# Prologue computation of the neighbour score vector s2: moved from PE transposes and matmuls to VectorE multiply-and-sum, with the surrounding prologue steps reordered

A Trainium2 kernel in raw Bass, reviewed for correctness before it was run.

## The reference

~~~python
import numpy as np
import jax
import jax.numpy as jnp
def _softmax(x, axis=-1):
    return jax.nn.softmax(x, axis=axis)
def _gelu(x):
    return jax.nn.gelu(x, approximate=True)
def _silu(x):
    return jax.nn.silu(x)
def _sigmoid(x):
    return jax.nn.sigmoid(x)
def _layernorm(x, axis=-1, eps=1e-05):
    m = jnp.mean(x, axis=axis, keepdims=True)
    v = jnp.var(x, axis=axis, keepdims=True)
    return (x - m) / jnp.sqrt(v + eps)
def _scatter_add(tgt, idx, src, axis=0):
    return tgt.at[idx].add(src)
def _segment_sum(src, seg, n):
    return jax.ops.segment_sum(src, seg, n)
kernel_name = 'mk_adj_ffn_d1_adj_r2_12a894'
def setup_inputs(seed: int=0):
    np.random.seed(seed)
    _w = jnp.asarray
    def _rec_inputs():
        import jax
        import jax.numpy as jnp
        _gk = jax.random.key(seed)
        x = -0.0005207 + 1.001 * jax.random.normal(jax.random.fold_in(_gk, 1), (4096, 128), jnp.float32)
        _a = jax.random.bernoulli(jax.random.fold_in(_gk, 2), 0.00195312, (4096, 4096))
        _af = _a.astype(jnp.float32)
        adj = _af
        return (x, adj)
    x, adj = _rec_inputs()
    def _L0_gnn_setup():
        import jax, jax.numpy as jnp
        import numpy as np
        N, M, D = (4096, 4096, 128)
        GAMMA = 0.1
        NEG = -9000000000000000.0
        XAVIER_GAIN = 1.414
        key = jax.random.key(seed)
        k1, k2, k3, k4, k5 = jax.random.split(key, 5)
        input1 = jax.random.normal(k1, (N, D), dtype=jnp.float32)
        input2 = jax.random.normal(k2, (M, D), dtype=jnp.float32)
        adj = (jax.random.uniform(k3, (N, M)) < 0.004).astype(jnp.float32)
        std = XAVIER_GAIN * float(np.sqrt(2.0 / (D + 1)))
        a1 = jax.random.normal(k4, (D, 1), dtype=jnp.float32) * std
        a2 = jax.random.normal(k5, (D, 1), dtype=jnp.float32) * std
        return {'input1': input1, 'input2': input2, 'adj': adj, 'a1': a1, 'a2': a2}
    _L0_gnn_all = _L0_gnn_setup()
    _L0_gnn_in = {k: v for k, v in _L0_gnn_all.items() if k in ('input2', 'a1', 'a2')}
    del _L0_gnn_all
    def _L0_ffn_setup():
        import jax, jax.numpy as jnp
        import numpy as np
        IN_CH = 128
        OUT_CH = 128
        key = jax.random.key(seed)
        kx, kw, kb = jax.random.split(key, 3)
        x = jax.random.normal(kx, (8, 2048, IN_CH), dtype=jnp.float32)
        bound = 1.0 / np.sqrt(IN_CH)
        weight = jax.random.uniform(kw, (OUT_CH, IN_CH), dtype=jnp.float32, minval=-bound, maxval=bound)
        bias = jax.random.uniform(kb, (OUT_CH,), dtype=jnp.float32, minval=-bound, maxval=bound)
        return {'x': x, 'weight': weight, 'bias': bias}
    _L0_ffn_all = _L0_ffn_setup()
    _L0_ffn_in = {k: v for k, v in _L0_ffn_all.items() if k in ('weight', 'bias')}
    del _L0_ffn_all
    return {'x': x, 'adj': adj, 'L0_gnn_input2': _L0_gnn_in['input2'], 'L0_gnn_a1': _L0_gnn_in['a1'], 'L0_gnn_a2': _L0_gnn_in['a2'], 'L0_ffn_weight': _L0_ffn_in['weight'], 'L0_ffn_bias': _L0_ffn_in['bias']}
def reference(x, adj, L0_gnn_input2, L0_gnn_a1, L0_gnn_a2, L0_ffn_weight, L0_ffn_bias):
    import jax
    import jax.numpy as jnp
    def _L0_gnn_ref(input1, input2, adj, a1, a2):
        import jax, jax.numpy as jnp
        import numpy as np
        N, M, D = (4096, 4096, 128)
        GAMMA = 0.1
        NEG = -9000000000000000.0
        XAVIER_GAIN = 1.414
        e = input1 @ a1 + (input2 @ a2).T
        e = jnp.where(e > 0, e, 0.2 * e)
        att = jnp.where(adj > 0, e, NEG)
        att = jax.nn.softmax(att, axis=1)
        deg = jnp.sum(adj, axis=1, keepdims=True)
        att = att * deg
        att = GAMMA * att + (1.0 - GAMMA) * adj
        return att @ input2
    def _L0_ffn_ref(x, weight, bias):
        import jax, jax.numpy as jnp
        import numpy as np
        IN_CH = 128
        OUT_CH = 128
        return jnp.einsum('bsi,oi->bso', x, weight) + bias
    x = x + _L0_gnn_ref(_layernorm(x, axis=-1), L0_gnn_input2, adj, L0_gnn_a1, L0_gnn_a2)
    x = x + _L0_ffn_ref(_layernorm(x, axis=-1)[None], L0_ffn_weight, L0_ffn_bias)[0]
    return x
_drawn_inputs = setup_inputs
def setup_inputs(seed=0):
    import zlib
    import numpy as np
    out = dict(_drawn_inputs(seed))
    spreads = {}
    factors = {'L0_ffn_bias': 3.466}
    for name, (base, spread) in spreads.items():
        noise = np.random.default_rng([zlib.crc32(name.encode()), seed]).standard_normal(out[name].shape)
        drawn = base * np.exp(spread * noise) if base else spread * noise
        out[name] = jnp.asarray(drawn.astype(out[name].dtype))
    for name, factor in factors.items():
        out[name] = (out[name] * factor).astype(out[name].dtype)
    return out
~~~

## The kernel before

This version passed the check below.

~~~python
from contextlib import ExitStack
from math import log
import concourse.bass as bass
from concourse import mybir
ALU = mybir.AluOpType
ACT = mybir.ActivationFunctionType
AX = mybir.AxisListType
F32 = mybir.dt.float32
F16 = mybir.dt.float16
BF16 = mybir.dt.bfloat16
P = 128
N, M, D = 4096, 4096, 128
TILES = 2
CHUNK = TILES * P
CHUNKS = N // CHUNK
JT = M // P
QUARTERS = 4
QJ = JT // QUARTERS
RJ = 6
SJ = QJ - RJ
WC = D + 1
EPS = 1e-5
SLOPE = 0.2
GAMMA = 0.1
WSCALE = 4096.0
LOSCALE = 2048.0
STEEP = -1e30
TINY = 1e-30
EPI = 7
PRE = 7
def gnn_ffn(nc, x, adj, in2, a1, a2, w_t, bias, s1_rows, out):
    with ExitStack() as ctx:
        def sb(name, shape, dt):
            return ctx.enter_context(nc.sbuf_tensor(name, shape, dt))
        def ps(name, shape, dt):
            return ctx.enter_context(nc.psum_tensor(name, shape, dt))
        def sem(name):
            return ctx.enter_context(nc.semaphore(name))
        stage = sb("stage", [P, QUARTERS, QJ * CHUNK], F32)
        adj_b = [sb(f"adj_b{b}", [P, JT, CHUNK], BF16) for b in range(2)]
        plus = [sb(f"plus{b}", [P, JT, CHUNK], BF16) for b in range(2)]
        minus = [sb(f"minus{b}", [P, JT, CHUNK], BF16) for b in range(2)]
        steep = sb("steep", [P, 2, RJ, CHUNK], BF16)
        w_y = sb("w_y", [P, JT, 2, WC], F16)
        w_u = sb("w_u", [P, JT, 2, WC], F16)
        w_v = sb("w_v", [P, JT, 2, WC], F16)
        in2_f = plus[1][:, :, :].rearrange("p a b -> p (a b)").bitcast(F32).rearrange(
            "p (t d) -> p t d", d=D)
        scratch = minus[1][:, :, :].rearrange("p a b -> p (a b)").bitcast(F32)
        val = [scratch[:, b * QJ * WC:(b + 1) * QJ * WC].rearrange("p (t d) -> p t d", d=WC)
               for b in range(2)]
        in2_t = plus[0][:, :, :].rearrange("p a b -> p (a b)").bitcast(F32)
        a1_bc = sb("a1_bc", [P, D], F32)
        a2_col = sb("a2_col", [P, 1], F32)
        bias_bc = sb("bias_bc", [P, D], F32)
        wt_sb = sb("wt_sb", [P, D], F32)
        ident = sb("ident", [P, P], F32)
        ones = sb("ones", [P, P], F32)
        neg_half = sb("neg_half", [P, TILES], F32)
        junk = sb("junk", [P, TILES, D], F32)
        s2 = sb("s2", [P, JT], F32)
        neg_s2 = sb("neg_s2", [P, JT], F32)
        steep_s2 = sb("steep_s2", [P, JT], F32)
        s2_max = sb("s2_max", [P, 1], F32)
        top = sb("top", [P, 1], F32)
        g_col = sb("g_col", [P, 1], F32)
        bd_arg = sb("bd_arg", [P, 2, JT], F32)
        bd = sb("bd", [P, 2, JT], F32)
        x_pre = [sb(f"x_pre{b}", [P, TILES, D], F32) for b in range(2)]
        x_res = [sb(f"x_res{b}", [P, TILES, D], F32) for b in range(2)]
        pre_st = sb("pre_st", [P, TILES, 6], F32)
        pre_mv = sb("pre_mv", [P, TILES, 2], F32)
        pre_dot = [sb(f"pre_dot{b}", [P, TILES], F32) for b in range(2)]
        pre_var = sb("pre_var", [P, TILES], F32)
        pre_rstd = [sb(f"pre_rstd{b}", [P, TILES], F32) for b in range(2)]
        pre_s1 = [sb(f"pre_s1_{b}", [P, TILES], F32) for b in range(2)]
        pre_h = sb("pre_h", [P, TILES], F32)
        ac_arg = [sb(f"ac_arg{b}", [P, 3, TILES], F32) for b in range(2)]
        ac = [sb(f"ac{b}", [P, 3, TILES], F32) for b in range(2)]
        s1_bc = [sb(f"s1_bc{b}", [P, CHUNK], F32) for b in range(2)]
        num = [sb(f"num{t}", [P, WC], F32) for t in range(TILES)]
        num2 = [sb(f"num2_{t}", [P, WC], F32) for t in range(TILES)]
        lin = [sb(f"lin{t}", [P, D], F32) for t in range(TILES)]
        lin2 = [sb(f"lin2_{t}", [P, D], F32) for t in range(TILES)]
        zc = [sb(f"zc{t}", [P, 3], F32) for t in range(TILES)]
        deg = [sb(f"deg{t}", [P, 1], F32) for t in range(TILES)]
        x1 = [sb(f"x1_{b}", [P, TILES, D], F32) for b in range(2)]
        post_st = sb("post_st", [P, TILES, 6], F32)
        post_mv = sb("post_mv", [P, TILES, 2], F32)
        post_var = sb("post_var", [P, TILES], F32)
        post_rstd = sb("post_rstd", [P, TILES], F32)
        xn = sb("xn", [P, TILES, D], F32)
        xn_t = sb("xn_t", [P, TILES * P], F32)
        x1_bias = sb("x1_bias", [P, TILES, D], F32)
        o_buf = [sb(f"o_buf{b}", [P, TILES * D], F32) for b in range(2)]
        acc_y = [ps(f"acc_y{t}", [P, 512], F32) for t in range(TILES)]
        acc_u = [ps(f"acc_u{t}", [P, 512], F32) for t in range(TILES)]
        acc_v = [ps(f"acc_v{t}", [P, 512], F32) for t in range(TILES)]
        turned = ps("turned", [P, 512], F32)
        small = ps("small", [P, 512], F32)
        xnt_ps = turned[:, 0:CHUNK]
        ffn_ps = small[:, 0:CHUNK]
        in2_t_ps = [acc_u[0], acc_u[1]]
        s2_ps = acc_v[0][:, 0:JT]
        g_ps = acc_v[1][:, 0:P]
        g_bc_ps = acc_v[1][:, P:P + 1]
        in2_landed = [sem(f"in2_landed{q}") for q in range(QUARTERS)]
        a2_landed = sem("a2_landed")
        a1_landed = sem("a1_landed")
        ffn_w_landed = sem("ffn_w_landed")
        adj_landed = [sem(f"adj_landed{q}") for q in range(QUARTERS)]
        xpre_landed = [sem(f"xpre_landed{b}") for b in range(2)]
        xres_landed = [sem(f"xres_landed{b}") for b in range(2)]
        out_stored = [sem(f"out_stored{b}") for b in range(2)]
        s1_stored = [sem(f"s1_stored{b}") for b in range(2)]
        s1_landed = [sem(f"s1_landed{b}") for b in range(2)]
        consts_ready = sem("consts_ready")
        ident_zeroed = sem("ident_zeroed")
        waits_apart = sem("waits_apart")
        wy_high = sem("wy_high")
        wy_ready = sem("wy_ready")
        in2_turned = sem("in2_turned")
        in2_t_ready = sem("in2_t_ready")
        s2_done = sem("s2_done")
        s2_ready = sem("s2_ready")
        s2_signs = sem("s2_signs")
        smax_ready = sem("smax_ready")
        smax_turned = sem("smax_turned")
        top_ready = sem("top_ready")
        top_spread = sem("top_spread")
        g_ready = sem("g_ready")
        bd_arg_ready = sem("bd_arg_ready")
        bd_ready = sem("bd_ready")
        val_ready = sem("val_ready")
        uv_high = sem("uv_high")
        u_low = sem("u_low")
        v_low = sem("v_low")
        pre_stats = sem("pre_stats")
        pre_moments = sem("pre_moments")
        pre_pool = sem("pre_pool")
        pre_scaled = sem("pre_scaled")
        ac_ready = sem("ac_ready")
        cast_done = sem("cast_done")
        steep_done = sem("steep_done")
        plus_ready = sem("plus_ready")
        minus_ready = sem("minus_ready")
        tile_done = sem("tile_done")
        num_ready = sem("num_ready")
        epi_step = sem("epi_step")
        y_done = sem("y_done")
        lin_step = sem("lin_step")
        y_left = sem("y_left")
        tile_left = sem("tile_left")
        post_stats = sem("post_stats")
        post_moments = sem("post_moments")
        post_pool = sem("post_pool")
        xn_ready = sem("xn_ready")
        xn_turned = sem("xn_turned")
        xnt_ready = sem("xnt_ready")
        ffn_done = sem("ffn_done")
        x1b_ready = sem("x1b_ready")
        out_ready = sem("out_ready")
        def cols(tile):
            return slice(tile * P, (tile + 1) * P)
        def run_slots(eng, slot):
            for c in range(4):
                slot(c, c % 2)
            with eng.Fori(2, CHUNKS // 2 - 1) as pair:
                slot(2 * pair, 0)
                slot(2 * pair + 1, 1)
            slot(CHUNKS - 2, 0)
            slot(CHUNKS - 1, 1)
        def landed(n, b):
            return 16 * (n // 2 + 1) if isinstance(n, int) else 8 * (n - b) + 16
        def inner(c):
            return not isinstance(c, int) or c >= 1
        def ahead(c, k):
            return not isinstance(c, int) or c + k < CHUNKS
        def wait_apart(eng, signal, value):
            eng.wait_ge(signal, value)
            eng.sem_inc(waits_apart)
        block = ctx.enter_context(nc.Block())
        @block.sync
        def _(sp):
            def load_adj(n, q):
                sp.dma_start(stage[:, q, :], adj[n, q]).then_inc(adj_landed[q], 16)
            def store_s1(n, b):
                sp.wait_ge(pre_pool, PRE * n + 3)
                sp.dma_start(s1_rows[n].rearrange("(t p) -> p t", p=P), pre_s1[b][:, :],
                             allow_slow_non_contiguous=True).then_inc(s1_stored[b], 16)
            def spread_s1(n, b):
                sp.wait_ge(s1_stored[b], landed(n, b))
                if not isinstance(n, int) or n >= 2:
                    sp.wait_ge(steep_done, 4 * n - 4)
                    sp.wait_ge(plus_ready, 4 * n - 4)
                sp.dma_start(s1_bc[b][:, :], s1_rows[n].partition_broadcast(P)).then_inc(s1_landed[b], 16)
            sp.dma_start(a2_col[:, :], a2.rearrange("(p o) -> p o", o=1)).then_inc(a2_landed, 16)
            for q in range(QUARTERS):
                sp.dma_start(in2_f[:, q * QJ:(q + 1) * QJ, :], in2[:, q]).then_inc(in2_landed[q], 16)
            sp.dma_start(a1_bc[:, :], a1.partition_broadcast(P)).then_inc(a1_landed, 16)
            for b in range(2):
                sp.dma_start(x_pre[b][:, :, :], x[b]).then_inc(xpre_landed[b], 16)
            load_adj(0, 0)
            load_adj(0, 1)
            store_s1(0, 0)
            load_adj(0, 2)
            spread_s1(0, 0)
            load_adj(0, 3)
            sp.dma_start(x_res[0][:, :, :], x[0]).then_inc(xres_landed[0], 16)
            store_s1(1, 1)
            sp.dma_start(wt_sb[:, :], w_t).then_inc(ffn_w_landed, 16)
            sp.dma_start(bias_bc[:, :], bias.partition_broadcast(P)).then_inc(ffn_w_landed, 16)
            spread_s1(1, 1)
            for q in range(QUARTERS):
                sp.wait_ge(cast_done, q + 1)
                load_adj(1, q)
            def slot(c, b):
                if ahead(c, 2):
                    sp.wait_ge(pre_scaled, c + 1)
                    sp.dma_start(x_pre[b][:, :, :], x[c + 2]).then_inc(xpre_landed[b], 16)
                if ahead(c, 1):
                    if inner(c):
                        sp.wait_ge(y_left, 2 * c)
                    sp.dma_start(x_res[1 - b][:, :, :], x[c + 1]).then_inc(xres_landed[1 - b], 16)
                if ahead(c, 2):
                    for q in range(QUARTERS):
                        sp.wait_ge(cast_done, 4 * c + 5 + q)
                        load_adj(c + 2, q)
                        if q == 1:
                            store_s1(c + 2, b)
                        if q == 2:
                            spread_s1(c + 2, b)
                if inner(c):
                    sp.wait_ge(out_ready, c)
                    sp.dma_start(out[c - 1], o_buf[1 - b][:, :]).then_inc(out_stored[1 - b], 16)
            run_slots(sp, slot)
            last = (CHUNKS - 1) % 2
            sp.wait_ge(out_ready, CHUNKS)
            sp.dma_start(out[CHUNKS - 1], o_buf[last][:, :]).then_inc(out_stored[last], 16)
            for b in range(2):
                sp.wait_ge(out_stored[b], 16 * CHUNKS // 2)
        @block.gpsimd
        def _(pool):
            nc.gpsimd.memset(ident[:, :], 0.0).then_inc(ident_zeroed, 1)
            nc.gpsimd.memset(ones[:, :], 1.0)
            nc.gpsimd.memset(neg_half[:, :], -0.5)
            pool.wait_ge(ident_zeroed, 1)
            nc.gpsimd.affine_select(out=ident[:, :], in_=ident[:, :], compare_op=ALU.not_equal, fill=1.0,
                                    base=0, pattern=[[-1, P]], channel_multiplier=1).then_inc(consts_ready, 1)
            def scales(n, b, first):
                wait_apart(pool, pre_moments, TILES * (n + 1))
                nc.gpsimd.tensor_scalar(pre_var[:, :], pre_mv[:, :, 1], EPS, None,
                                        ALU.add).then_inc(pre_pool, 1)
                pool.wait_ge(pre_pool, PRE * n + 1)
                nc.gpsimd.tensor_tensor(pre_rstd[b][:, :], pre_var[:, :], neg_half[:, :],
                                        ALU.pow).then_inc(pre_pool, 1)
                pool.wait_ge(pre_pool, PRE * n + 2)
                pool.wait_ge(pre_scaled, n + 1)
                if not isinstance(n, int) or n >= 2:
                    pool.wait_ge(ac_ready, n - 1)
                    pool.wait_ge(s1_stored[b], landed(n, b) - 16)
                nc.gpsimd.tensor_tensor(pre_s1[b][:, :], pre_dot[b][:, :], pre_rstd[b][:, :],
                                        ALU.mult).then_inc(pre_pool, 1)
                wait_apart(pool, pre_pool, PRE * n + 3)
                if first:
                    pool.wait_ge(g_ready, 1)
                nc.gpsimd.tensor_scalar(pre_h[:, :], pre_s1[b][:, :], g_col[:, 0:1], None,
                                        ALU.add).then_inc(pre_pool, 1)
                wait_apart(pool, pre_pool, PRE * n + 4)
                nc.gpsimd.tensor_scalar(ac_arg[b][:, 0, :], pre_h[:, :], 1.0 - SLOPE, 0.0,
                                        ALU.mult, ALU.min).then_inc(pre_pool, 1)
                nc.gpsimd.tensor_scalar(ac_arg[b][:, 2, :], pre_h[:, :], SLOPE - 1.0, 0.0,
                                        ALU.mult, ALU.min).then_inc(pre_pool, 1)
                wait_apart(pool, pre_pool, PRE * n + 6)
                nc.gpsimd.tensor_scalar(ac_arg[b][:, 1, :], ac_arg[b][:, 0, :], -log(LOSCALE), None,
                                        ALU.add).then_inc(pre_pool, 1)
            def post(n, b):
                wait_apart(pool, post_moments, TILES * (n + 1))
                nc.gpsimd.tensor_scalar(post_var[:, :], post_mv[:, :, 1], EPS, None,
                                        ALU.add).then_inc(post_pool, 1)
                pool.wait_ge(post_pool, 2 * n + 1)
                nc.gpsimd.tensor_tensor(post_rstd[:, :], post_var[:, :], neg_half[:, :],
                                        ALU.pow).then_inc(post_pool, 1)
                if not inner(n):
                    pool.wait_ge(ffn_w_landed, 32)
                else:
                    pool.wait_ge(out_ready, n)
                for t in range(TILES):
                    last_add = nc.gpsimd.tensor_tensor(x1_bias[:, t, :], x1[b][:, t, :], bias_bc[:, :], ALU.add)
                last_add.then_inc(x1b_ready, 1)
            scales(0, 0, True)
            scales(1, 1, False)
            def slot(c, b):
                if inner(c):
                    post(c - 1, 1 - b)
                if ahead(c, 2):
                    scales(c + 2, b, False)
            run_slots(pool, slot)
            post(CHUNKS - 1, (CHUNKS - 1) % 2)
        @block.scalar
        def _(act):
            def cast(n, q, b):
                act.wait_ge(adj_landed[q], 16 * (n + 1))
                if not isinstance(n, int) or n >= 2:
                    act.wait_ge(y_done, 2 * n - 2)
                    act.wait_ge(minus_ready, 4 * n - 4)
                nc.scalar.activation(adj_b[b][:, q * QJ:(q + 1) * QJ, :], stage[:, q, :], ACT.Copy)\
                    .then_inc(cast_done, 1)
            def sign_tests(n, q, b):
                h = q % 2
                if q >= 2 or not isinstance(n, int) or n >= 1:
                    act.wait_ge(plus_ready, 4 * n + q - 1)
                for k in range(RJ):
                    jt = q * QJ + SJ + k
                    ins = nc.scalar.activation(steep[:, h, k, :], s1_bc[b][:, :], ACT.Relu,
                                               bias=steep_s2[:, jt:jt + 1], scale=STEEP)
                ins.then_inc(steep_done, 1)
            def exps(n, b):
                act.wait_ge(pre_pool, PRE * (n + 1))
                if not isinstance(n, int) or n >= 2:
                    act.wait_ge(tile_left, 2 * n - 2)
                nc.scalar.activation(ac[b][:, :, :], ac_arg[b][:, :, :], ACT.Exp).then_inc(ac_ready, 1)
            def numerator(n, t, b):
                act.wait_ge(tile_done, 2 * n + t + 1)
                act.wait_ge(ac_ready, n + 1)
                nc.scalar.activation(num[t][:, :], acc_u[t][:, 0:WC], ACT.Copy,
                                     scale=ac[b][:, 0, t:t + 1]).then_inc(num_ready, 1)
            def copy_turned(n):
                act.wait_ge(xn_turned, n + 1)
                if inner(n):
                    act.wait_ge(ffn_done, n)
                nc.scalar.activation(xn_t[:, :], xnt_ps, ACT.Copy).then_inc(xnt_ready, 1)
            for q in range(QUARTERS):
                act.wait_ge(in2_landed[q], 16)
                nc.scalar.activation(w_y[:, q * QJ:(q + 1) * QJ, 0, 0:D], in2_f[:, q * QJ:(q + 1) * QJ, :],
                                     ACT.Copy, scale=WSCALE).then_inc(wy_high, 1)
                for k in range(2 * q, 2 * q + 2):
                    act.wait_ge(in2_turned, k + 1)
                    nc.scalar.activation(in2_t[:, k * 512:(k + 1) * 512], in2_t_ps[k % 2][:, :],
                                         ACT.Copy).then_inc(in2_t_ready, 1)
            act.wait_ge(bd_arg_ready, 2)
            nc.scalar.activation(bd[:, :, :], bd_arg[:, :, :], ACT.Exp).then_inc(bd_ready, 1)
            act.wait_ge(s2_signs, 2)
            for q in range(QUARTERS):
                act.wait_ge(val_ready, 2 * q + 2)
                nc.scalar.activation(w_u[:, q * QJ:(q + 1) * QJ, 0, :], val[q % 2], ACT.Copy,
                                     scale=1.0 / LOSCALE).then_inc(uv_high, 1)
                cast(0, q, 0)
            act.wait_ge(s1_landed[0], 16)
            for q in range(QUARTERS):
                sign_tests(0, q, 0)
            for q in range(QUARTERS):
                act.wait_ge(val_ready, 2 * (QUARTERS + q) + 2)
                nc.scalar.activation(w_v[:, q * QJ:(q + 1) * QJ, 0, :], val[q % 2], ACT.Copy).then_inc(uv_high, 1)
                cast(1, q, 1)
            exps(0, 0)
            def slot(c, b):
                def prepare(q):
                    if ahead(c, 1):
                        if q == 0:
                            act.wait_ge(s1_landed[1 - b], landed(c + 1, 1 - b))
                        if inner(c):
                            cast(c + 1, q, 1 - b)
                        sign_tests(c + 1, q, 1 - b)
                prepare(0)
                prepare(1)
                numerator(c, 0, b)
                prepare(2)
                if inner(c):
                    copy_turned(c - 1)
                prepare(3)
                if ahead(c, 1):
                    exps(c + 1, 1 - b)
                numerator(c, 1, b)
            run_slots(act, slot)
            copy_turned(CHUNKS - 1)
        @block.tensor
        def _(pe):
            def turn(n):
                pe.wait_ge(xn_ready, n + 1)
                if inner(n):
                    pe.wait_ge(xnt_ready, n)
                for t in range(TILES):
                    ins = nc.tensor.transpose(xnt_ps[:, cols(t)], xn[:, t, :], ident[:, :])
                ins.then_inc(xn_turned, 1)
            def linear(n):
                pe.wait_ge(xnt_ready, n + 1)
                if inner(n):
                    pe.wait_ge(out_ready, n)
                for t in range(TILES):
                    ins = nc.tensor.matmul(ffn_ps[:, cols(t)], xn_t[:, cols(t)], wt_sb[:, :],
                                           start=True, stop=True)
                ins.then_inc(ffn_done, 1)
            def product(acc, left, right, t, ready, c, weights):
                for q in range(QUARTERS):
                    if t == 0:
                        pe.wait_ge(ready, 4 * c + q + 1)
                        if not inner(c):
                            pe.wait_ge(weights, q + 1)
                    for jt in range(q * QJ, (q + 1) * QJ):
                        ins = nc.tensor.matmul(acc[:, 0:2 * WC], left[:, jt, cols(t)],
                                               right[:, jt, :, :].rearrange("p a b -> p (a b)"),
                                               start=(jt == 0), stop=(jt == JT - 1))
                return ins
            pe.wait_ge(consts_ready, 1)
            for k in range(JT // 4):
                pe.wait_ge(in2_landed[k // 2], 16)
                if k >= 2:
                    pe.wait_ge(in2_t_ready, k - 1)
                for i in range(4):
                    ins = nc.tensor.transpose(in2_t_ps[k % 2][:, cols(i)], in2_f[:, 4 * k + i, :], ident[:, :])
                ins.then_inc(in2_turned, 1)
            pe.wait_ge(a2_landed, 16)
            for jt in range(JT):
                if jt % 4 == 0:
                    pe.wait_ge(in2_t_ready, jt // 4 + 1)
                ins = nc.tensor.matmul(s2_ps[:, jt:jt + 1], in2_t[:, cols(jt)], a2_col[:, :],
                                       start=True, stop=True)
            ins.then_inc(s2_done, 1)
            pe.wait_ge(smax_ready, 1)
            nc.tensor.transpose(g_ps[0:1, :], s2_max[:, :], ident[:, :]).then_inc(smax_turned, 1)
            pe.wait_ge(top_ready, 1)
            nc.tensor.matmul(g_bc_ps, ones[0:1, :], top[0:1, :], start=True, stop=True).then_inc(top_spread, 1)
            def y_product(n, b):
                for t in range(TILES):
                    if inner(n):
                        pe.wait_ge(y_left, 2 * n + t - 1)
                    product(acc_y[t], adj_b[b], w_y, t, cast_done, n, wy_ready).then_inc(y_done, 1)
            def u_product(n, t, b):
                if inner(n):
                    pe.wait_ge(tile_left, 2 * n + t - 1)
                else:
                    pe.wait_ge(g_ready, 1)
                product(acc_u[t], plus[b], w_u, t, plus_ready, n, u_low)
            def v_product(n, t, b):
                product(acc_v[t], minus[b], w_v, t, minus_ready, n, v_low).then_inc(tile_done, 1)
            y_product(0, 0)
            def slot(c, b):
                if inner(c):
                    u_product(c, 0, b)
                    v_product(c, 0, b)
                    if isinstance(c, int) and c == 1:
                        pe.wait_ge(ffn_w_landed, 32)
                    turn(c - 1)
                    u_product(c, 1, b)
                    v_product(c, 1, b)
                    linear(c - 1)
                    if ahead(c, 1):
                        y_product(c + 1, 1 - b)
                else:
                    for t in range(TILES):
                        u_product(0, t, 0)
                    y_product(1, 1)
                    for t in range(TILES):
                        v_product(0, t, 0)
            run_slots(pe, slot)
            turn(CHUNKS - 1)
            linear(CHUNKS - 1)
        @block.vector
        def _(dve):
            def pre_start(n, b):
                dve.wait_ge(xpre_landed[b], landed(n, b))
                if inner(n):
                    dve.wait_ge(pre_pool, PRE * n)
                for t in range(TILES):
                    nc.vector.bn_stats(pre_st[:, t, :], x_pre[b][:, t, :]).then_inc(pre_stats, 1)
                wait_apart(dve, pre_stats, TILES * (n + 1))
                for t in range(TILES):
                    nc.vector.bn_aggr(pre_mv[:, t, :], pre_st[:, t, :]).then_inc(pre_moments, 1)
                if not inner(n):
                    dve.wait_ge(a1_landed, 16)
                for t in range(TILES):
                    dve.wait_ge(pre_moments, TILES * n + t + 1)
                    ins = nc.vector.scalar_tensor_tensor(
                        out=junk[:, t, :], in0=x_pre[b][:, t, :], scalar=pre_mv[:, t, 0:1], in1=a1_bc[:, :],
                        op0=ALU.subtract, op1=ALU.mult, accum_out=pre_dot[b][:, t:t + 1])
                ins.then_inc(pre_scaled, 1)
            def masks(n, q, b):
                lo, mid, hi = q * QJ, q * QJ + SJ, (q + 1) * QJ
                dve.wait_ge(cast_done, 4 * n + q + 1)
                for jt in range(lo, mid):
                    nc.vector.scalar_tensor_tensor(out=plus[b][:, jt, :], in0=s1_bc[b][:, :],
                                                   scalar=neg_s2[:, jt:jt + 1], in1=adj_b[b][:, jt, :],
                                                   op0=ALU.is_gt, op1=ALU.mult)
                dve.wait_ge(steep_done, 4 * n + q + 1)
                nc.vector.tensor_tensor(plus[b][:, mid:hi, :], adj_b[b][:, mid:hi, :], steep[:, q % 2, :, :],
                                        ALU.is_gt).then_inc(plus_ready, 1)
                dve.wait_ge(plus_ready, 4 * n + q + 1)
                nc.vector.tensor_tensor(minus[b][:, lo:hi, :], adj_b[b][:, lo:hi, :], plus[b][:, lo:hi, :],
                                        ALU.subtract).then_inc(minus_ready, 1)
            def linear_part(n, t, b):
                g = 2 * n + t
                y_scale = (1.0 - GAMMA) / WSCALE
                if t == 0:
                    dve.wait_ge(xres_landed[b], landed(n, b))
                dve.wait_ge(y_done, g + 1)
                if inner(n):
                    dve.wait_ge(tile_left, g - 1)
                nc.vector.scalar_tensor_tensor(out=lin[t][:, :], in0=acc_y[t][:, 0:D], scalar=y_scale,
                                               in1=x_res[b][:, t, :], op0=ALU.mult,
                                               op1=ALU.add).then_inc(lin_step, 1)
                nc.vector.tensor_scalar(deg[t][:, :], acc_y[t][:, D:WC], GAMMA, None,
                                        ALU.mult).then_inc(lin_step, 1)
                dve.wait_ge(lin_step, 2 * g + 2)
                nc.vector.scalar_tensor_tensor(out=lin2[t][:, :], in0=acc_y[t][:, WC:WC + D], scalar=y_scale,
                                               in1=lin[t][:, :], op0=ALU.mult,
                                               op1=ALU.add).then_inc(y_left, 1)
            def epilogue(n, t, b):
                g = 2 * n + t
                def after(step):
                    dve.wait_ge(epi_step, EPI * g + step)
                dve.wait_ge(num_ready, g + 1)
                nc.vector.scalar_tensor_tensor(out=num2[t][:, :], in0=acc_u[t][:, WC:2 * WC],
                                               scalar=ac[b][:, 1, t:t + 1], in1=num[t][:, :],
                                               op0=ALU.mult, op1=ALU.add).then_inc(epi_step, 1)
                after(1)
                nc.vector.scalar_tensor_tensor(out=num[t][:, :], in0=acc_v[t][:, 0:WC],
                                               scalar=ac[b][:, 2, t:t + 1], in1=num2[t][:, :],
                                               op0=ALU.mult, op1=ALU.add).then_inc(epi_step, 1)
                after(2)
                nc.vector.scalar_tensor_tensor(out=num2[t][:, :], in0=acc_v[t][:, WC:2 * WC],
                                               scalar=ac[b][:, 2, t:t + 1], in1=num[t][:, :],
                                               op0=ALU.mult, op1=ALU.add).then_inc(epi_step, 1)
                after(3)
                nc.vector.tensor_scalar(zc[t][:, 0:1], num2[t][:, D:WC], TINY, None, ALU.max).then_inc(epi_step, 1)
                after(4)
                nc.vector.reciprocal(zc[t][:, 1:2], zc[t][:, 0:1]).then_inc(epi_step, 1)
                after(5)
                nc.vector.tensor_tensor(zc[t][:, 2:3], zc[t][:, 1:2], deg[t][:, :], ALU.mult).then_inc(epi_step, 1)
                after(6)
                dve.wait_ge(y_left, g + 1)
                nc.vector.scalar_tensor_tensor(out=x1[b][:, t, :], in0=num2[t][:, 0:D], scalar=zc[t][:, 2:3],
                                               in1=lin2[t][:, :], op0=ALU.mult, op1=ALU.add)\
                    .then_inc(epi_step, 1)
                after(7)
                nc.vector.bn_stats(post_st[:, t, :], x1[b][:, t, :]).then_inc(tile_left, 1)
            def post_start(n):
                if inner(n):
                    wait_apart(dve, post_pool, 2 * n)
                wait_apart(dve, tile_left, 2 * n + 2)
                for t in range(TILES):
                    nc.vector.bn_aggr(post_mv[:, t, :], post_st[:, t, :]).then_inc(post_moments, 1)
            def post_end(n, b):
                dve.wait_ge(post_pool, 2 * n + 2)
                dve.wait_ge(post_moments, 2 * n + 2)
                if inner(n):
                    dve.wait_ge(xn_turned, n)
                for t in range(TILES):
                    ins = nc.vector.tensor_scalar(xn[:, t, :], x1[b][:, t, :], post_mv[:, t, 0:1],
                                                  post_rstd[:, t:t + 1], ALU.subtract, ALU.mult)
                ins.then_inc(xn_ready, 1)
            def finish(n, b):
                dve.wait_ge(ffn_done, n + 1)
                dve.wait_ge(x1b_ready, n + 1)
                if not isinstance(n, int) or n >= 2:
                    dve.wait_ge(out_stored[b], 16 * (n // 2) if isinstance(n, int) else 8 * (n - b))
                nc.vector.tensor_tensor(o_buf[b][:, :], ffn_ps, x1_bias[:, :, :].rearrange("p a b -> p (a b)"),
                                        ALU.add).then_inc(out_ready, 1)
            nc.vector.memset(w_y[:, :, 0, D:WC], 1.0)
            nc.vector.memset(w_y[:, :, 1, D:WC], 0.0)
            def high_low_y(q):
                qs = slice(q * QJ, (q + 1) * QJ)
                dve.wait_ge(wy_high, q + 1)
                nc.vector.scalar_tensor_tensor(out=w_y[:, qs, 1, 0:D], in0=in2_f[:, qs, :], scalar=WSCALE,
                                               in1=w_y[:, qs, 0, 0:D], op0=ALU.mult,
                                               op1=ALU.subtract).then_inc(wy_ready, 1)
            high_low_y(0)
            high_low_y(1)
            pre_start(0, 0)
            high_low_y(2)
            dve.wait_ge(s2_done, 1)
            nc.vector.tensor_copy(s2[:, :], s2_ps).then_inc(s2_ready, 1)
            dve.wait_ge(s2_ready, 1)
            nc.vector.tensor_reduce(s2_max[:, :], s2[:, :], AX.X, ALU.max).then_inc(smax_ready, 1)
            nc.vector.tensor_scalar(neg_s2[:, :], s2[:, :], -1.0, None, ALU.mult).then_inc(s2_signs, 1)
            nc.vector.tensor_scalar(steep_s2[:, :], s2[:, :], STEEP, None, ALU.mult).then_inc(s2_signs, 1)
            dve.wait_ge(smax_turned, 1)
            nc.vector.tensor_reduce(top[0:1, :], g_ps[0:1, :], AX.X, ALU.max).then_inc(top_ready, 1)
            high_low_y(3)
            dve.wait_ge(top_spread, 1)
            nc.vector.tensor_copy(g_col[:, :], g_bc_ps).then_inc(g_ready, 1)
            dve.wait_ge(g_ready, 1)
            nc.vector.tensor_scalar(bd_arg[:, 0, :], s2[:, :], g_col[:, 0:1], None,
                                    ALU.subtract).then_inc(bd_arg_ready, 1)
            nc.vector.tensor_scalar(bd_arg[:, 1, :], s2[:, :], g_col[:, 0:1], SLOPE,
                                    ALU.subtract, ALU.mult).then_inc(bd_arg_ready, 1)
            pre_start(1, 1)
            lift = [WSCALE * LOSCALE, WSCALE]
            def value(k, q, step):
                qs = slice(q * QJ, (q + 1) * QJ)
                if step >= 2:
                    dve.wait_ge(uv_high, step - 1)
                    dve.wait_ge(u_low, min(step - 1, QUARTERS))
                    if step >= QUARTERS + 2:
                        dve.wait_ge(v_low, step - 1 - QUARTERS)
                v = val[q % 2]
                nc.vector.scalar_tensor_tensor(
                    out=v[:, :, 0:D], in0=in2_f[:, qs, :], scalar=lift[k],
                    in1=bd[:, k, qs].unsqueeze(2).to_broadcast([P, QJ, D]),
                    op0=ALU.mult, op1=ALU.mult).then_inc(val_ready, 1)
                nc.vector.tensor_scalar(v[:, :, D], bd[:, k, qs], lift[k], None, ALU.mult).then_inc(val_ready, 1)
            def remainder(k, q, step):
                qs = slice(q * QJ, (q + 1) * QJ)
                dve.wait_ge(uv_high, step + 1)
                dve.wait_ge(val_ready, 2 * step + 2)
                w, low = (w_u, u_low) if k == 0 else (w_v, v_low)
                nc.vector.scalar_tensor_tensor(out=w[:, qs, 1, :], in0=w[:, qs, 0, :],
                                               scalar=-lift[k] / WSCALE, in1=val[q % 2],
                                               op0=ALU.mult, op1=ALU.add).then_inc(low, 1)
            dve.wait_ge(bd_ready, 1)
            value(0, 0, 0)
            for q in range(1, QUARTERS):
                value(0, q, q)
                remainder(0, q - 1, q - 1)
            remainder(0, QUARTERS - 1, QUARTERS - 1)
            dve.wait_ge(s1_landed[0], 16)
            dve.wait_ge(s2_signs, 2)
            for q in range(QUARTERS):
                masks(0, q, 0)
            for t in range(TILES):
                linear_part(0, t, 0)
            value(1, 0, QUARTERS)
            for q in range(1, QUARTERS):
                value(1, q, QUARTERS + q)
                remainder(1, q - 1, QUARTERS + q - 1)
            remainder(1, QUARTERS - 1, 2 * QUARTERS - 1)
            def slot(c, b):
                if inner(c):
                    for t in range(TILES):
                        linear_part(c, t, b)
                    post_end(c - 1, 1 - b)
                if ahead(c, 2):
                    pre_start(c + 2, b)
                if ahead(c, 1):
                    dve.wait_ge(s1_landed[1 - b], landed(c + 1, 1 - b))
                    masks(c + 1, 0, 1 - b)
                    masks(c + 1, 1, 1 - b)
                epilogue(c, 0, b)
                if ahead(c, 1):
                    masks(c + 1, 2, 1 - b)
                    masks(c + 1, 3, 1 - b)
                if inner(c):
                    finish(c - 1, 1 - b)
                epilogue(c, 1, b)
                post_start(c)
            run_slots(dve, slot)
            last = CHUNKS - 1
            post_end(last, last % 2)
            finish(last, last % 2)
def kernel(x, adj, L0_gnn_input2, L0_gnn_a1, L0_gnn_a2, L0_ffn_weight, L0_ffn_bias):
    import numpy as np
    import concourse.bacc as bacc
    from concourse.bass_utils import run_bass_kernel_spmd
    adj_tiles = np.ascontiguousarray(
        np.asarray(adj).reshape(CHUNKS, P, TILES, P, QUARTERS, QJ).transpose(0, 4, 3, 5, 2, 1)
    ).reshape(CHUNKS, QUARTERS, P, QJ * CHUNK)
    arrays = {
        "x": np.asarray(x).reshape(CHUNKS, P, TILES, D),
        "adj": adj_tiles,
        "in2": np.asarray(L0_gnn_input2).reshape(P, QUARTERS, QJ, D),
        "a1": np.asarray(L0_gnn_a1).reshape(D),
        "a2": np.asarray(L0_gnn_a2).reshape(D),
        "w_t": np.ascontiguousarray(np.asarray(L0_ffn_weight).T),
        "bias": np.asarray(L0_ffn_bias),
    }
    nc = bacc.Bacc("TRN2", target_bir_lowering=False, num_devices=1)
    aps = [nc.dram_tensor(name, a.shape, F32, kind="ExternalInput").ap() for name, a in arrays.items()]
    s1_rows = nc.dram_tensor("s1_rows", (CHUNKS, CHUNK), F32, kind="Internal").ap()
    out = nc.dram_tensor("out", (CHUNKS, P, TILES * D), F32, kind="ExternalOutput").ap()
    gnn_ffn(nc, *aps, s1_rows, out)
    got = run_bass_kernel_spmd(nc, [arrays], core_ids=[0])
    return got.results[0]["out"].reshape(N, D)
~~~

## The change

The kernel needs s2 = input2 @ a2 in a column layout, one value per partition and neighbour tile. Instead of transposing all of input2 through PSUM, copying it back with ScalarE and running 32 thin matmuls, VectorE multiplies each `in2_f[:, jt, :]` by a broadcast `a2_bc` and sums along the free dimension straight into `s2[:, jt:jt + 1]`. This frees TensorE and ScalarE during the prologue and drops three semaphores. The low halves of `w_y` are computed later, so that the chain towards `g_col` and `bd_arg` starts earlier.

~~~diff
--- before.py
+++ after.py
@@ -48,11 +48,11 @@
             "p (t d) -> p t d", d=D)
         scratch = minus[1][:, :, :].rearrange("p a b -> p (a b)").bitcast(F32)
         val = [scratch[:, b * QJ * WC:(b + 1) * QJ * WC].rearrange("p (t d) -> p t d", d=WC)
                for b in range(2)]
-        in2_t = plus[0][:, :, :].rearrange("p a b -> p (a b)").bitcast(F32)
+        product_out = plus[0][:, :, :].rearrange("p a b -> p (a b)").bitcast(F32)
         a1_bc = sb("a1_bc", [P, D], F32)
-        a2_col = sb("a2_col", [P, 1], F32)
+        a2_bc = sb("a2_bc", [P, D], F32)
         bias_bc = sb("bias_bc", [P, D], F32)
         wt_sb = sb("wt_sb", [P, D], F32)
         ident = sb("ident", [P, P], F32)
         ones = sb("ones", [P, P], F32)
@@ -99,10 +99,8 @@
         turned = ps("turned", [P, 512], F32)
         small = ps("small", [P, 512], F32)
         xnt_ps = turned[:, 0:CHUNK]
         ffn_ps = small[:, 0:CHUNK]
-        in2_t_ps = [acc_u[0], acc_u[1]]
-        s2_ps = acc_v[0][:, 0:JT]
         g_ps = acc_v[1][:, 0:P]
         g_bc_ps = acc_v[1][:, P:P + 1]
         in2_landed = [sem(f"in2_landed{q}") for q in range(QUARTERS)]
         a2_landed = sem("a2_landed")
@@ -118,11 +116,8 @@
         ident_zeroed = sem("ident_zeroed")
         waits_apart = sem("waits_apart")
         wy_high = sem("wy_high")
         wy_ready = sem("wy_ready")
-        in2_turned = sem("in2_turned")
-        in2_t_ready = sem("in2_t_ready")
-        s2_done = sem("s2_done")
         s2_ready = sem("s2_ready")
         s2_signs = sem("s2_signs")
         smax_ready = sem("smax_ready")
         smax_turned = sem("smax_turned")
@@ -193,9 +188,9 @@
                 if not isinstance(n, int) or n >= 2:
                     sp.wait_ge(steep_done, 4 * n - 4)
                     sp.wait_ge(plus_ready, 4 * n - 4)
                 sp.dma_start(s1_bc[b][:, :], s1_rows[n].partition_broadcast(P)).then_inc(s1_landed[b], 16)
-            sp.dma_start(a2_col[:, :], a2.rearrange("(p o) -> p o", o=1)).then_inc(a2_landed, 16)
+            sp.dma_start(a2_bc[:, :], a2.partition_broadcast(P)).then_inc(a2_landed, 16)
             for q in range(QUARTERS):
                 sp.dma_start(in2_f[:, q * QJ:(q + 1) * QJ, :], in2[:, q]).then_inc(in2_landed[q], 16)
             sp.dma_start(a1_bc[:, :], a1.partition_broadcast(P)).then_inc(a1_landed, 16)
             for b in range(2):
@@ -333,12 +328,8 @@
             for q in range(QUARTERS):
                 act.wait_ge(in2_landed[q], 16)
                 nc.scalar.activation(w_y[:, q * QJ:(q + 1) * QJ, 0, 0:D], in2_f[:, q * QJ:(q + 1) * QJ, :],
                                      ACT.Copy, scale=WSCALE).then_inc(wy_high, 1)
-                for k in range(2 * q, 2 * q + 2):
-                    act.wait_ge(in2_turned, k + 1)
-                    nc.scalar.activation(in2_t[:, k * 512:(k + 1) * 512], in2_t_ps[k % 2][:, :],
-                                         ACT.Copy).then_inc(in2_t_ready, 1)
             act.wait_ge(bd_arg_ready, 2)
             nc.scalar.activation(bd[:, :, :], bd_arg[:, :, :], ACT.Exp).then_inc(bd_ready, 1)
             act.wait_ge(s2_signs, 2)
             for q in range(QUARTERS):
@@ -402,22 +393,8 @@
                                                right[:, jt, :, :].rearrange("p a b -> p (a b)"),
                                                start=(jt == 0), stop=(jt == JT - 1))
                 return ins
             pe.wait_ge(consts_ready, 1)
-            for k in range(JT // 4):
-                pe.wait_ge(in2_landed[k // 2], 16)
-                if k >= 2:
-                    pe.wait_ge(in2_t_ready, k - 1)
-                for i in range(4):
-                    ins = nc.tensor.transpose(in2_t_ps[k % 2][:, cols(i)], in2_f[:, 4 * k + i, :], ident[:, :])
-                ins.then_inc(in2_turned, 1)
-            pe.wait_ge(a2_landed, 16)
-            for jt in range(JT):
-                if jt % 4 == 0:
-                    pe.wait_ge(in2_t_ready, jt // 4 + 1)
-                ins = nc.tensor.matmul(s2_ps[:, jt:jt + 1], in2_t[:, cols(jt)], a2_col[:, :],
-                                       start=True, stop=True)
-            ins.then_inc(s2_done, 1)
             pe.wait_ge(smax_ready, 1)
             nc.tensor.transpose(g_ps[0:1, :], s2_max[:, :], ident[:, :]).then_inc(smax_turned, 1)
             pe.wait_ge(top_ready, 1)
             nc.tensor.matmul(g_bc_ps, ones[0:1, :], top[0:1, :], start=True, stop=True).then_inc(top_spread, 1)
@@ -563,28 +540,33 @@
                 dve.wait_ge(wy_high, q + 1)
                 nc.vector.scalar_tensor_tensor(out=w_y[:, qs, 1, 0:D], in0=in2_f[:, qs, :], scalar=WSCALE,
                                                in1=w_y[:, qs, 0, 0:D], op0=ALU.mult,
                                                op1=ALU.subtract).then_inc(wy_ready, 1)
-            high_low_y(0)
-            high_low_y(1)
+            dve.wait_ge(a2_landed, 16)
+            for q in range(QUARTERS):
+                dve.wait_ge(in2_landed[q], 16)
+                for jt in range(q * QJ, (q + 1) * QJ):
+                    ins = nc.vector.tensor_tensor_reduce(product_out[:, jt * D:(jt + 1) * D], in2_f[:, jt, :],
+                                                         a2_bc[:, :], 1.0, 0.0, ALU.mult, ALU.add,
+                                                         s2[:, jt:jt + 1])
+            ins.then_inc(s2_ready, 1)
             pre_start(0, 0)
-            high_low_y(2)
-            dve.wait_ge(s2_done, 1)
-            nc.vector.tensor_copy(s2[:, :], s2_ps).then_inc(s2_ready, 1)
             dve.wait_ge(s2_ready, 1)
             nc.vector.tensor_reduce(s2_max[:, :], s2[:, :], AX.X, ALU.max).then_inc(smax_ready, 1)
             nc.vector.tensor_scalar(neg_s2[:, :], s2[:, :], -1.0, None, ALU.mult).then_inc(s2_signs, 1)
             nc.vector.tensor_scalar(steep_s2[:, :], s2[:, :], STEEP, None, ALU.mult).then_inc(s2_signs, 1)
             dve.wait_ge(smax_turned, 1)
             nc.vector.tensor_reduce(top[0:1, :], g_ps[0:1, :], AX.X, ALU.max).then_inc(top_ready, 1)
-            high_low_y(3)
+            high_low_y(0)
             dve.wait_ge(top_spread, 1)
             nc.vector.tensor_copy(g_col[:, :], g_bc_ps).then_inc(g_ready, 1)
             dve.wait_ge(g_ready, 1)
             nc.vector.tensor_scalar(bd_arg[:, 0, :], s2[:, :], g_col[:, 0:1], None,
                                     ALU.subtract).then_inc(bd_arg_ready, 1)
             nc.vector.tensor_scalar(bd_arg[:, 1, :], s2[:, :], g_col[:, 0:1], SLOPE,
                                     ALU.subtract, ALU.mult).then_inc(bd_arg_ready, 1)
+            for q in range(1, QUARTERS):
+                high_low_y(q)
             pre_start(1, 1)
             lift = [WSCALE * LOSCALE, WSCALE]
             def value(k, q, step):
                 qs = slice(q * QJ, (q + 1) * QJ)
~~~

## The check

The check is the build for the chip, then a run in the instruction-level simulator with its race detector on. The run must end, and the outputs must be finite and agree with the reference within bounds. The ways it can end:

A. it passes
B. a data race: two accesses to the same memory (SBUF, PSUM or DRAM) that nothing orders, a PSUM bank conflict among them
C. a semaphore race: a wait that different increments can meet, or an increment or clear that is not ordered with a wait and can change what the wait sees
D. deadlock or hang: instructions wait on each other for ever, whether the build finds the cycle, the simulator stops, or the run times out
E. NaN or inf turns up in an output or on the way
F. wrong values: finite, but they differ from the reference by more than the check allows
G. a read of memory that was never written or still holds another tile's data, or an access out of bounds
H. the build refuses the kernel: no space, an operand or instruction that the hardware rules do not allow, or a check of the builder such as low-precision accumulation
I. the chip stops the program with an error

## The review, before the run

**Arithmetic and layout.** The old path gave `s2[p, jt] = sum_d in2_f[p, jt, d] * a2[d]` through a transpose and a matmul. The new call multiplies `in2_f[:, jt, :]` ([128,128]) by `a2_bc` ([128,128]) and accumulates into the same column. Host `a2` is already `reshape(D)`, so `a2.partition_broadcast(P)` is the same form as the working `a1` load. Everything is fp32. The leaky ReLU is continuous, so a rounding flip near e = 0 changes almost nothing.

**s2 read after write on VectorE.** Only the last of 32 calls carries `ins.then_inc(s2_ready, 1)`, and `dve.wait_ge(s2_ready, 1)` precedes `s2_max`, `neg_s2`, `steep_s2` and `bd_arg`. One signal on the last compute instruction of an engine covers that engine's earlier compute instructions. `masks` already relies on that: its `plus` writes carry no signal until the `is_gt` tensor_tensor. The one increment meets the one wait value. Back-to-back accumulator outputs into different columns already occur in `pre_start`.

**product_out over plus[0].** 32*256 bf16 is 16384 bytes, or 4096 fp32, exactly 32*128. The slices are disjoint and never read. The next writer is `masks(0, q, 0)` on the same engine, after the `s2_ready` wait. TensorE reads `plus[0]` only after `plus_ready`. ScalarE no longer writes there.

**in2_f over plus[1].** Each quarter is read after `dve.wait_ge(in2_landed[q], 16)`. Its overwriter, `masks(1, ...)`, comes after all `value` calls on VectorE. ScalarE's reads are covered by `wy_high`, which every `high_low_y` waits for. The TensorE readers are gone.

**a2_bc.** One DMA writes it, `a2_landed` reaches 16, and VectorE waits for 16. No other reader remains.

**PSUM.** `acc_u` and `acc_v[0]` lose their prologue use; their first writers use `start=(jt == 0)`. `acc_v[1]` still holds `g_ps` and `g_bc_ps`. The spread matmul waits for `top_ready`, so VectorE has finished with `g_ps`. Tile-0 `u_product` waits for `g_ready` before any `v_product` can reuse the bank. `y_product(0, 0)` uses `acc_y`, a different bank from the one VectorE reads.

**Deadlock.**
- TensorE now goes from `consts_ready` to `smax_ready`.
- VectorE reaches `smax_ready` from in2, a2, x and a1 loads, all issued before SP's first wait.
- `high_low_y(0)` needs `wy_high` 1, which ScalarE gives after the in2 load alone.
- ScalarE then waits for `bd_arg_ready` 2, which needs `smax_turned` and `top_spread`; neither needs ScalarE.
- `high_low_y(1..3)` needs `wy_high` 2 to 4, already given before ScalarE waits.
- `pre_start(1, 1)` needs `pre_pool` 7; GpSimd gets there after `g_ready`, which VectorE has already raised.
- `y_product(0, 0)` needs `wy_ready` 1 to 4 and `cast_done` 1 to 4; VectorE raises the former before `value`, and the casts follow `val_ready`.

No cycle closes.

**Counts.** `wy_high` and `wy_ready` still total 4 each, `s2_signs` 2, `bd_arg_ready` 2. No removed semaphore (`in2_turned`, `in2_t_ready`, `s2_done`) is still named.

**Space.** `a2_bc` adds 508 bytes. Total SBUF is about 209.5 kB per partition against about 212,800 usable bytes (the Trainium skill's SBUF page gives about 208 KiB). Padding small tensors to 32 bytes adds under 1 KiB.

**Engine rules.** Both inputs start at partition 0, so the two-quadrant hazard on the Trainium skill's VectorE page does not apply. Dtypes are 4-byte and shapes match.

**Uninitialised reads.** All 32 columns of `s2` are written. The `w_y` memsets still precede every `wy_ready`.

**Least trusted place.** `nc.vector.tensor_tensor_reduce(..., 1.0, 0.0, ALU.mult, ALU.add, s2[:, jt:jt + 1])` is a builder call the earlier version never used. If its positional order is not scale, initial value, op0, op1, accumulator, or the target lacks it, the build may stop. The order shown is coherent: scale 1, start 0, multiply, then add.

Chances: A 79%, B 4%, C 1%, D 2%, E 1%, F 3%, G 1%, H 8%, I 1%.
Forecast: A.

## The result

The version passed the check.

## Why

The version passed. The before version passed too, so fresh grounds were needed for what the change touched: the new VectorE reduction with its load and scratch, the removed TensorE and ScalarE steps, and the moved prologue steps.

**s2.** Thirty-two calls each write one column of `s2`. `ins.then_inc(s2_ready, 1)` stands after both loops, so the semaphore gets one increment, from the last call. `dve.wait_ge(s2_ready, 1)` precedes the first reader, `s2_max`. The earlier calls are on the same in-order queue. The before version already relied on this form: in `pre_start` two calls write columns of `pre_dot` through `accum_out`, and only the last signals `pre_scaled`. Had the increment stood inside the loop with the wait still at 1, the first column alone would have met it.

**Inputs of the reduction.** VectorE used to reach `in2_f` only behind `wy_high`, so the landing of the data was implied. Now it reads first and waits for itself: `dve.wait_ge(in2_landed[q], 16)` per quarter and `dve.wait_ge(a2_landed, 16)` once. Without the `in2_landed` line nothing would order its reads of `in2_f` after that load.

**Scratch.** `product_out` views `plus[0]`: 32*256 bf16 is 16384 bytes, which is 32 slices of 128 fp32. Nothing reads it. The next writer, `masks(0, q, 0)`, follows the `s2_ready` wait on the same engine. Had it been placed over `plus[1]`, it would have overwritten `in2_f`.

**in2_f.** Its last readers are still the `value` calls. `high_low_y(1)` to `high_low_y(3)` now read it after `bd_arg`. The overwriter, `masks(1, ...)`, is in `slot`. Before it, the last `remainder`, at step 7, passes `dve.wait_ge(val_ready, 2 * step + 2)`, that is 16. That is all of the two increments from each of eight `value` calls, and it comes after the `high_low_y` reads in queue order. ScalarE's reads are closed by `wy_high` 4.

**PSUM.** `acc_v[1]` holds `g_ps` and `g_bc_ps`. TensorE writes the second only after `top_ready`, which VectorE's read of the first raises. The products reach that bank only after `u_product` has waited for `g_ready`. `acc_u` and `acc_v[0]` simply lose a user, and `start=(jt == 0)` opens every later group.

**Progress.** ScalarE gives `wy_high` 1 to 4 from the `in2` loads alone, then waits for `bd_arg_ready`. Besides the input loads and its own increments, VectorE needs `wy_high` 1, `smax_turned` and `top_spread` to reach it. `pre_start(1, 1)` waits for `pre_pool` 7. GpSimd's fourth increment needs `g_ready`, which VectorE raises earlier in its own order. Had `pre_start(1, 1)` been moved above the copy into `g_col`, VectorE would have waited for GpSimd and GpSimd for VectorE.

**The new call.** The build took `tensor_tensor_reduce` and the outputs agreed, so its positional arguments do what the change needs.

**Not settled.** No error figure is printed, so the margin against the matmul form is unknown. Timing before and after is not shown. The slips above are not run; their outcomes are read from the code.

## On a chip

The simulator pass leaves open whether, on silicon, the increment attached to a `tensor_tensor_reduce` comes after its value has landed in `s2`. The Trainium skill's page on VectorE perf modes says that an op that also writes its accumulator is two instructions, and that an unguarded same-engine read of a fresh [P,1] statistic came back stale. The code does wait on `s2_ready`; nothing shown measures this call on a chip.

## The review in hindsight

The forecast of A was right. The deciding steps were the count on `s2_ready` (one increment, last call, one wait value) and the walk through the prologue, which placed `g_ready` before `pre_start(1, 1)`. The review also named a thing the code alone could not close, the argument order of `tensor_tensor_reduce`, and put its largest failing chance, 8% for H, there. The result settled that point.

One argument was thinner than it needed to be. For the reuse of `in2_f` it said that `masks(1, ...)` "comes after all `value` calls on VectorE", which is program order only. The code also has an explicit wait that orders it: the `val_ready` wait in `remainder`, which reaches 16 before `slot` begins. The SBUF total of about 209.5 kB holds when added up from the declarations.

## What to carry to other kernels

When a computation moves to another engine, list what that engine knew only through the old path, such as a landed load implied by another engine's semaphore, and check that it now waits for it itself. Where many calls on one in-order compute engine (not DMAs, which may finish out of order) fill one buffer and a single increment signals it, check that the increment belongs to the last call and that a wait precedes the first reader, even on the same engine. When steps are moved within a prologue, walk each engine's waits again and look for one that now stands before the signal its provider needs.
